# Pool-side completion wait in the scan part of the mixer phase, with the semaphore clear between pipelined blocks

A Trainium2 kernel in raw Bass, reviewed for correctness before it was run.

## The reference

~~~python
import numpy as np
import jax
import jax.numpy as jnp
def _softmax(x, axis=-1):
    return jax.nn.softmax(x, axis=axis)
def _gelu(x):
    return jax.nn.gelu(x, approximate=True)
def _silu(x):
    return jax.nn.silu(x)
def _sigmoid(x):
    return jax.nn.sigmoid(x)
def _layernorm(x, axis=-1, eps=1e-05):
    m = jnp.mean(x, axis=axis, keepdims=True)
    v = jnp.var(x, axis=axis, keepdims=True)
    return (x - m) / jnp.sqrt(v + eps)
def _scatter_add(tgt, idx, src, axis=0):
    return tgt.at[idx].add(src)
def _segment_sum(src, seg, n):
    return jax.ops.segment_sum(src, seg, n)
kernel_name = 'mk_macaron_d2_jaxref_r8_7e9cab'
def setup_inputs(seed: int=0):
    np.random.seed(seed)
    _w = jnp.asarray
    def _L0_attn_setup():
        import jax, jax.numpy as jnp
        import numpy as np
        HEADS = 16
        KV_HEADS = 8
        DIMS = 64
        IN_DIMS = 128
        B, S = (2, 256)
        def rope(x):
            seq_len, dim = (x.shape[-2], x.shape[-1])
            thetas = 1.0 / 1250 ** (jnp.arange(0, dim, 2) / dim)
            ang = jnp.arange(1, seq_len + 1)[:, None] * thetas[None, :]
            cos, sin = (jnp.cos(ang), jnp.sin(ang))
            xe, xo = (x[..., ::2], x[..., 1::2])
            real = xe * cos - xo * sin
            imag = xe * sin + xo * cos
            return jnp.stack([real, imag], axis=-1).reshape(x.shape)
        key = jax.random.key(seed)
        k1, k2, k3, k4, k5 = jax.random.split(key, 5)
        q = jax.random.normal(k1, (B, S, IN_DIMS), dtype=jnp.float32)
        sd = 1.0 / np.sqrt(IN_DIMS)
        Wq = jax.random.normal(k2, (IN_DIMS, HEADS * DIMS), dtype=jnp.float32) * sd
        Wk = jax.random.normal(k3, (IN_DIMS, KV_HEADS * DIMS), dtype=jnp.float32) * sd
        Wv = jax.random.normal(k4, (IN_DIMS, KV_HEADS * DIMS), dtype=jnp.float32) * sd
        Wo = jax.random.normal(k5, (HEADS * DIMS, IN_DIMS), dtype=jnp.float32) / np.sqrt(HEADS * DIMS)
        return {'q': q, 'Wq': Wq, 'Wk': Wk, 'Wv': Wv, 'Wo': Wo}
    _L0_attn_in = _L0_attn_setup()
    def _L0_ffn_setup():
        import jax, jax.numpy as jnp
        import numpy as np
        INPUT_SIZE = 128
        OUTPUT_SIZE = 128
        key = jax.random.key(seed)
        kx, kt, kp, ktn, kpn = jax.random.split(key, 5)
        x = jax.random.normal(kx, (8, 256, INPUT_SIZE), dtype=jnp.float32)
        theta = jax.random.normal(kt, (INPUT_SIZE, OUTPUT_SIZE), dtype=jnp.float32) * 0.02
        phi = jax.random.normal(kp, (INPUT_SIZE, OUTPUT_SIZE), dtype=jnp.float32) * 0.02
        theta_noise = jax.random.normal(ktn, (INPUT_SIZE, OUTPUT_SIZE), dtype=jnp.float32) * 0.01
        phi_noise = jax.random.normal(kpn, (INPUT_SIZE, OUTPUT_SIZE), dtype=jnp.float32) * 0.01
        return {'x': x, 'theta': theta, 'phi': phi, 'theta_noise': theta_noise, 'phi_noise': phi_noise}
    _L0_ffn_in = _L0_ffn_setup()
    def _L1_attn_setup():
        import jax, jax.numpy as jnp
        import numpy as np
        D_MODEL = 128
        D_STATE = 64
        EXPAND = 2
        N_HEADS = 32
        NGROUPS = 1
        CHUNK = 128
        R = 2
        D_INNER = EXPAND * D_MODEL
        HEAD_DIM = D_INNER // N_HEADS
        BC = NGROUPS * D_STATE
        D_PROJ = D_INNER + D_INNER * R + BC * R + BC + 2 * N_HEADS + D_STATE // 2
        SCALE = (D_STATE * R) ** (-0.5)
        EPS = 1e-06
        NEG = -1e+30
        def _rms(x):
            return x * jax.lax.rsqrt(jnp.mean(x * x, axis=-1, keepdims=True) + EPS)
        def _rope(x, cos, sin):
            h = x.shape[-1] // 2
            x1, x2 = (x[..., :h], x[..., h:])
            return jnp.concatenate([x1 * cos - x2 * sin, x1 * sin + x2 * cos], axis=-1)
        key = jax.random.key(seed)
        ks = jax.random.split(key, 7)
        B, T = (2, 256)
        return {'x': jax.random.normal(ks[0], (B, T, D_MODEL), jnp.float32), 'W_in': jax.random.normal(ks[1], (D_MODEL, D_PROJ), jnp.float32) * 0.02, 'A_log': jax.random.normal(ks[2], (N_HEADS,), jnp.float32) * 0.5, 'dt_bias': jax.random.normal(ks[3], (N_HEADS,), jnp.float32) * 0.5, 'B_norm_bias': 1.0 + 0.1 * jax.random.normal(ks[4], (NGROUPS, D_STATE), jnp.float32), 'C_norm_bias': 1.0 + 0.1 * jax.random.normal(ks[5], (NGROUPS, D_STATE), jnp.float32), 'W_out': jax.random.normal(ks[6], (D_INNER, D_MODEL), jnp.float32) * 0.02}
    _L1_attn_in = _L1_attn_setup()
    def _L1_ffn_setup():
        import jax, jax.numpy as jnp
        import numpy as np
        TOP_K = 2
        key = jax.random.key(seed)
        k1, k2, k3 = jax.random.split(key, 3)
        B, S, D, E = (8, 256, 128, 8)
        x = jax.random.normal(k1, (B, S, D), dtype=jnp.float32)
        gate_w = jax.random.normal(k2, (E, D), dtype=jnp.float32) * (1.0 / np.sqrt(D))
        gate_b = jnp.zeros((E,), dtype=jnp.float32)
        expert_w = jax.random.normal(k3, (E, D, D), dtype=jnp.float32) * (1.0 / np.sqrt(D))
        expert_b = jnp.zeros((E, D), dtype=jnp.float32)
        return {'x': x, 'gate_w': gate_w, 'gate_b': gate_b, 'expert_w': expert_w, 'expert_b': expert_b}
    _L1_ffn_in = _L1_ffn_setup()
    _d = {'L0_attn_q': _L0_attn_in['q'], 'L0_attn_Wq': _L0_attn_in['Wq'], 'L0_attn_Wk': _L0_attn_in['Wk'], 'L0_attn_Wv': _L0_attn_in['Wv'], 'L0_attn_Wo': _L0_attn_in['Wo'], 'L0_ffn_theta': _L0_ffn_in['theta'], 'L0_ffn_phi': _L0_ffn_in['phi'], 'L0_ffn_theta_noise': _L0_ffn_in['theta_noise'], 'L0_ffn_phi_noise': _L0_ffn_in['phi_noise'], 'L1_attn_W_in': _L1_attn_in['W_in'], 'L1_attn_A_log': _L1_attn_in['A_log'], 'L1_attn_dt_bias': _L1_attn_in['dt_bias'], 'L1_attn_B_norm_bias': _L1_attn_in['B_norm_bias'], 'L1_attn_C_norm_bias': _L1_attn_in['C_norm_bias'], 'L1_attn_W_out': _L1_attn_in['W_out'], 'L1_ffn_gate_w': _L1_ffn_in['gate_w'], 'L1_ffn_gate_b': _L1_ffn_in['gate_b'], 'L1_ffn_expert_w': _L1_ffn_in['expert_w'], 'L1_ffn_expert_b': _L1_ffn_in['expert_b']}
    _x0 = _d['L0_attn_q']
    _d['L0_attn_q'] = jax.random.normal(jax.random.fold_in(jax.random.key(seed), 1), (16, 512, 128), dtype=_x0.dtype)
    del _x0
    return _d
def reference(L0_attn_q, L0_attn_Wq, L0_attn_Wk, L0_attn_Wv, L0_attn_Wo, L0_ffn_theta, L0_ffn_phi, L0_ffn_theta_noise, L0_ffn_phi_noise, L1_attn_W_in, L1_attn_A_log, L1_attn_dt_bias, L1_attn_B_norm_bias, L1_attn_C_norm_bias, L1_attn_W_out, L1_ffn_gate_w, L1_ffn_gate_b, L1_ffn_expert_w, L1_ffn_expert_b):
    def _L0_attn_ref(q, Wq, Wk, Wv, Wo):
        import jax, jax.numpy as jnp
        import numpy as np
        HEADS = 16
        KV_HEADS = 8
        DIMS = 64
        IN_DIMS = 128
        B, S = (2, 256)
        def rope(x):
            seq_len, dim = (x.shape[-2], x.shape[-1])
            thetas = 1.0 / 1250 ** (jnp.arange(0, dim, 2) / dim)
            ang = jnp.arange(1, seq_len + 1)[:, None] * thetas[None, :]
            cos, sin = (jnp.cos(ang), jnp.sin(ang))
            xe, xo = (x[..., ::2], x[..., 1::2])
            real = xe * cos - xo * sin
            imag = xe * sin + xo * cos
            return jnp.stack([real, imag], axis=-1).reshape(x.shape)
        batch, seq_len, in_dims = q.shape
        kv = q
        xq = rope(q @ Wq)
        xk = rope(kv @ Wk)
        xv = kv @ Wv
        xk = jnp.repeat(xk, 2, axis=-1)
        xv = jnp.repeat(xv, 2, axis=-1)
        xq = xq.reshape(batch, seq_len, HEADS, DIMS).transpose(0, 2, 1, 3)
        xk = xk.reshape(batch, seq_len, HEADS, DIMS).transpose(0, 2, 3, 1)
        xv = xv.reshape(batch, seq_len, HEADS, DIMS).transpose(0, 2, 1, 3)
        scale = (DIMS / HEADS) ** (-0.5)
        scores = jax.nn.softmax(xq @ xk * scale, axis=-1)
        out = (scores @ xv).transpose(0, 2, 1, 3).reshape(batch, seq_len, -1)
        return out @ Wo
    def _L0_ffn_ref(x, theta, phi, theta_noise, phi_noise):
        import jax, jax.numpy as jnp
        import numpy as np
        INPUT_SIZE = 128
        OUTPUT_SIZE = 128
        real = jnp.einsum('bti,io->bto', x, jnp.cos(theta + theta_noise))
        imag = jnp.einsum('bti,io->bto', x, jnp.sin(phi + phi_noise))
        return jnp.sqrt(real * real + imag * imag)
    def _L1_attn_ref(x, W_in, A_log, dt_bias, B_norm_bias, C_norm_bias, W_out):
        import jax, jax.numpy as jnp
        import numpy as np
        D_MODEL = 128
        D_STATE = 64
        EXPAND = 2
        N_HEADS = 32
        NGROUPS = 1
        CHUNK = 128
        R = 2
        D_INNER = EXPAND * D_MODEL
        HEAD_DIM = D_INNER // N_HEADS
        BC = NGROUPS * D_STATE
        D_PROJ = D_INNER + D_INNER * R + BC * R + BC + 2 * N_HEADS + D_STATE // 2
        SCALE = (D_STATE * R) ** (-0.5)
        EPS = 1e-06
        NEG = -1e+30
        def _rms(x):
            return x * jax.lax.rsqrt(jnp.mean(x * x, axis=-1, keepdims=True) + EPS)
        def _rope(x, cos, sin):
            h = x.shape[-1] // 2
            x1, x2 = (x[..., :h], x[..., h:])
            return jnp.concatenate([x1 * cos - x2 * sin, x1 * sin + x2 * cos], axis=-1)
        B, T, _ = x.shape
        L = CHUNK
        NC = T // L
        G, H, N, P = (NGROUPS, N_HEADS, D_STATE, HEAD_DIM)
        E = H // G
        proj = x @ W_in
        o = 0
        z = proj[..., :D_INNER]
        o = D_INNER
        x_raw = proj[..., o:o + D_INNER * R]
        o += D_INNER * R
        Bm = proj[..., o:o + BC * R]
        o += BC * R
        Cm = proj[..., o:o + BC]
        o += BC
        dt_raw = proj[..., o:o + H]
        o += H
        lam_raw = proj[..., o:o + H]
        o += H
        theta = proj[..., o:]
        x_raw = jax.nn.silu(x_raw)
        Bm = _rms(Bm.reshape(B, T, G, R, N)) * B_norm_bias[:, None, :]
        Cm = _rms(Cm.reshape(B, T, G, N)) * C_norm_bias
        A = -jnp.exp(A_log)
        dt = jnp.clip(jax.nn.softplus(dt_raw + dt_bias), 0.0001, 0.5)
        ang = -jnp.cumsum(jnp.mean(dt, axis=-1, keepdims=True) * theta, axis=1)
        cos, sin = (jnp.cos(ang), jnp.sin(ang))
        Cr = _rope(Cm, cos[:, :, None, :], sin[:, :, None, :])
        Br = _rope(Bm, cos[:, :, None, None, :], sin[:, :, None, None, :])
        xh = x_raw.reshape(B, T, H, R, P)
        log_dA = dt * A
        alpha = jnp.exp(log_dA)
        lam = jax.nn.sigmoid(lam_raw)
        xg = (lam * dt)[..., None, None] * xh
        x_prev = jnp.pad(xh, ((0, 0), (1, 0), (0, 0), (0, 0), (0, 0)))[:, :T]
        xb = ((1.0 - lam) * dt * alpha)[..., None, None] * x_prev
        Bb = jnp.pad(Br, ((0, 0), (1, 0), (0, 0), (0, 0), (0, 0)))[:, :T]
        def ch(a):
            return a.reshape(B, NC, L, *a.shape[2:])
        cum = jnp.cumsum(ch(log_dA), axis=2)
        mask = jnp.tril(jnp.ones((L, L), bool))
        diff = cum[:, :, :, None, :] - cum[:, :, None, :, :]
        dmat = jnp.exp(jnp.where(mask[None, None, :, :, None], diff, NEG))
        Cc = ch(Cr)
        Bgc, Bbc = (ch(Br), ch(Bb))
        xgc = ch(xg).reshape(B, NC, L, G, E, R, P)
        xbc = ch(xb).reshape(B, NC, L, G, E, R, P)
        sg = jnp.einsum('bclgn,bcmgrn->bclmgr', Cc, Bgc) * SCALE
        sb = jnp.einsum('bclgn,bcmgrn->bclmgr', Cc, Bbc) * SCALE
        dg = dmat.reshape(B, NC, L, L, G, E)
        y_intra = jnp.einsum('bclmgr,bclmge,bcmgerp->bclgep', sg, dg, xgc) + jnp.einsum('bclmgr,bclmge,bcmgerp->bclgep', sb, dg, xbc)
        dec_end = jnp.exp(cum[:, :, -1:, :] - cum).reshape(B, NC, L, G, E)
        st = (jnp.einsum('bclge,bclgrn,bclgerp->bcgenp', dec_end, Bgc, xgc) + jnp.einsum('bclge,bclgrn,bclgerp->bcgenp', dec_end, Bbc, xbc)).reshape(B, NC, H, N, P)
        cdec = jnp.exp(cum[:, :, -1, :])
        def step(S, inp):
            cd, s = inp
            return (cd[..., None, None] * S + s, S)
        _, Sprev = jax.lax.scan(step, jnp.zeros((B, H, N, P), x.dtype), (jnp.moveaxis(cdec, 1, 0), jnp.moveaxis(st, 1, 0)))
        Sprev = jnp.moveaxis(Sprev, 0, 1).reshape(B, NC, G, E, N, P)
        dec_in = jnp.exp(cum).reshape(B, NC, L, G, E)
        y_inter = SCALE * jnp.einsum('bclgn,bclge,bcgenp->bclgep', Cc, dec_in, Sprev)
        y = (y_intra + y_inter).reshape(B, T, D_INNER)
        y = _rms(y * jax.nn.silu(z))
        return y @ W_out
    def _L1_ffn_ref(x, gate_w, gate_b, expert_w, expert_b):
        import jax, jax.numpy as jnp
        import numpy as np
        TOP_K = 2
        gate = jnp.einsum('bsd,ed->bse', x, gate_w) + gate_b
        _, idx = jax.lax.top_k(gate, TOP_K)
        E = gate_w.shape[0]
        flat_idx = idx.reshape(-1)
        counts = jnp.zeros((E,), dtype=x.dtype).at[flat_idx].add(1.0)
        expert_out = jax.nn.relu(jnp.einsum('bsd,ehd->bseh', x, expert_w) + expert_b)
        total = flat_idx.size
        out = jnp.einsum('bseh,e->bsh', expert_out, counts) / total
        return out
    x = L0_attn_q
    x = x + 0.5 * _L0_ffn_ref(_layernorm(x, axis=-1), L0_ffn_theta, L0_ffn_phi, L0_ffn_theta_noise, L0_ffn_phi_noise)
    x = x + _L0_attn_ref(_layernorm(x, axis=-1), L0_attn_Wq, L0_attn_Wk, L0_attn_Wv, L0_attn_Wo)
    x = x + 0.5 * _L0_ffn_ref(_layernorm(x, axis=-1), L0_ffn_theta, L0_ffn_phi, L0_ffn_theta_noise, L0_ffn_phi_noise)
    x = x + 0.5 * _L1_ffn_ref(_layernorm(x, axis=-1), L1_ffn_gate_w, L1_ffn_gate_b, L1_ffn_expert_w, L1_ffn_expert_b)
    x = x + _L1_attn_ref(_layernorm(x, axis=-1), L1_attn_W_in, L1_attn_A_log, L1_attn_dt_bias, L1_attn_B_norm_bias, L1_attn_C_norm_bias, L1_attn_W_out)
    x = x + 0.5 * _L1_ffn_ref(_layernorm(x, axis=-1), L1_ffn_gate_w, L1_ffn_gate_b, L1_ffn_expert_w, L1_ffn_expert_b)
    return x
_drawn_inputs = setup_inputs
def setup_inputs(seed=0):
    import zlib
    import numpy as np
    out = dict(_drawn_inputs(seed))
    spreads = {'L1_ffn_gate_b': (0.0, 0.659), 'L1_ffn_expert_b': (0.0, 0.428)}
    factors = {'L0_ffn_theta': 8.0, 'L0_ffn_theta_noise': 8.0, 'L1_ffn_gate_w': 4.741}
    for name, (base, spread) in spreads.items():
        noise = np.random.default_rng([zlib.crc32(name.encode()), seed]).standard_normal(out[name].shape)
        drawn = base * np.exp(spread * noise) if base else spread * noise
        out[name] = jnp.asarray(drawn.astype(out[name].dtype))
    for name, factor in factors.items():
        out[name] = (out[name] * factor).astype(out[name].dtype)
    return out
~~~

## The kernel before

This version failed with a semaphore race:

~~~text
SemaphoreRace: Pool (I-8369) clears semaphore 193:m_rms from 1 to 0 but is not ordered after these increments of it, which may then land after it:
  Pool (I-8199) (incremented it to 1)
~~~

Parts that the change does not touch are left out, as marked.

~~~python
from contextlib import ExitStack
import numpy as np
import concourse.bass as bass
from concourse import mybir
F32 = mybir.dt.float32
F16 = mybir.dt.float16
U32 = mybir.dt.uint32
ALU = mybir.AluOpType
ACT = mybir.ActivationFunctionType
AX = mybir.AxisListType.X
P = 128
BATCH, SEQ, D = 16, 512, 128
NT = SEQ // P
HEADS, KVD, DH = 16, 512, 32
NG = 4
EXPERTS, TOPK = 8, 2
LN_EPS = 1e-5
STK = 3 * DH + 1
ATT_SCALE = float((64 / 16) ** -0.5)
def rope_tables():
    pos = np.arange(1, SEQ + 1, dtype=np.float32)
    def angles(dim):
# ... lines 23 to 43 left out
def attention_phase(nc, q_in, x3_out, w, cnt_acc):
    with ExitStack() as ctx:
        def sb(name, shape, dt=F32):
            return ctx.enter_context(nc.sbuf_tensor(name, shape, dt))
# ... lines 48 to 81 left out
        ps = ctx.enter_context(nc.psum_tensor("ps", [P, 8, 512], F32))
# ... lines 83 to 85 left out
        S = {n: ctx.enter_context(nc.semaphore("a_" + n)) for n in names}
# ... lines 87 to 96 left out
        AT = {"stats1": 0, "aggr1": 2, "xn1": 5, "turn1": 8, "evac1": 9, "ffn": 11, "squares": 13,
# ... lines 98 to 103 left out
        def iteration(i, par, new, mid, att, old, prefetch):
# ... lines 105 to 113 left out
            with nc.Block(no_gpsimd_drain=True) as block:
# ... lines 115 to 321 left out
                @block.gpsimd
                def _(pool):
                    g = nc.gpsimd
                    def reciprocal_deviations(lap):
                        pool.wait_ge(S["var"], lap)
                        g.tensor_tensor(rstd[:, a0:b0], veps[:, a0:b0], w["minus_half"][:, a0:b0],
                                        ALU.pow).then_inc(S["rstd"], 1)
                    if new or old:
                        reciprocal_deviations(1)
                        for k in range(nt // 2):
                            pool.wait_ge(S["sq"], k + 1)
                            t = tiles[2 * k]
                            g.tensor_tensor(hh[:, t:t + 2, :], sq[:, k % 2, :, 0, :], sq[:, k % 2, :, 1, :],
# ... lines 335 to 338 left out
                    if new:
                        for p in range(2 * NG):
                            pool.wait_ge(S["hi"], p + 1)
                            g.tensor_tensor(lo[:, par, p // NG, p % NG, :], rot[:, p % 2, :],
                                            hi[:, par, p // NG, p % NG, :], ALU.subtract).then_inc(S["lo"], 1)
                        pool.wait_ge(S["lo"], 2 * NG)
                @block.tensor
                def _(pe):
# ... lines 347 to 495 left out
TWO_PI_HI = 6.28125
TWO_PI_LO = float(2 * np.pi - 6.28125)
ROUND = 1.5 * 2.0 ** 23
# ... lines 499 to 505 left out
def consts_p1():
    return {
        "rope": rope_tables(),
        "ident": np.eye(P, dtype=np.float32),
        "iota": np.tile(np.arange(EXPERTS, dtype=np.float32), (P, NT, 1)),
# ... lines 511 to 525 left out
def load_layer0(nc, ctx, ins, cnt_acc):
    sb = lambda name, shape, dt=F32: ctx.enter_context(nc.sbuf_tensor(name, shape, dt))
# ... lines 528 to 531 left out
    with ExitStack() as tmp:
        sbt = lambda name, shape: tmp.enter_context(nc.sbuf_tensor(name, shape, F32))
        wo2, ang, red, k = sbt("wo2", [P, NG, 2, D]), sbt("ang", [P, 4, D]), sbt("red", [P, 2, D]), sbt("kk", [P, 2, D])
        loaded, vd, sn = (tmp.enter_context(nc.semaphore("l_" + n)) for n in ("loaded", "dve", "sin"))
# ... lines 536 to 566 left out
N_STATE, R, HP, M_HEADS = 64, 2, 8, 32
D_INNER = M_HEADS * HP
BLK = 32
RMS_EPS = 1e-6
STATE_SCALE = float((N_STATE * R) ** -0.5)
CLAMP = 85.0
DT_MIN, DT_MAX = 1e-4, 0.5
# ... lines 574 to 605 left out
def load_layer1(nc, ctx, ins):
    sb = lambda name, shape: ctx.enter_context(nc.sbuf_tensor(name, shape, F32))
# ... lines 608 to 616 left out
    with ExitStack() as tmp:
        loaded, vd, ex = (tmp.enter_context(nc.semaphore("k_" + n)) for n in ("loaded", "dve", "exp"))
# ... lines 619 to 637 left out
def expert_weights(nc, tag, w, cnt_acc, ew):
    with ExitStack() as tmp:
        share = tmp.enter_context(nc.sbuf_tensor(tag + "share", [P, EXPERTS], F32))
        pc = tmp.enter_context(nc.psum_tensor(tag + "pc", [P, NT * TOPK * EXPERTS], F32))
        counted, vd = (tmp.enter_context(nc.semaphore(tag + n)) for n in ("counted", "dve"))
# ... lines 643 to 665 left out
MIXER_AT = {
# ... lines 667 to 672 left out
def mixer_phase(nc, x_in, x_out, w, ew, cnt_acc):
    with ExitStack() as ctx:
        def sb(name, shape, dt=F32):
            return ctx.enter_context(nc.sbuf_tensor("m_" + name, shape, dt))
# ... lines 677 to 705 left out
        yz, yy = sb("yz", [P, 2, NT, D_INNER]), sb("yy", [P, D_INNER])
        ms, rms, yzT = sb("ms", [P, NT]), sb("rms", [P, 2, NT]), sb("yzT", [P, NT, 2, P])
        gl, g8 = sb("gl", [P, NT, EXPERTS]), sb("g8", [P, NT, 8])
        gix, gif = sb("gix", [P, NT, 8], U32), sb("gif", [P, NT, TOPK])
        onehot = sb("onehot", [P, NT, TOPK, EXPERTS])
        ps = ctx.enter_context(nc.psum_tensor("m_ps", [P, 8, 512], F32))
        names = ("x_in", "x_out", "dve", "pool", "act", "var", "rstd", "xn", "xT", "xnT", "ex", "relu", "ex_v",
                 "added", "sum", "y", "kept", "pr_x", "pr_z", "ev_x", "ev_z", "ev_th", "u", "soft", "dtl",
                 "beta", "prep_ps", "sq", "ms_bc", "bcn", "ang", "sin", "mid", "wgt", "dec", "rp_p", "br",
                 "bt_ps", "bt", "g_ps", "gs", "gt", "xv_v", "xv_p", "ymm", "y_read", "st_mm", "state", "yz",
                 "ms", "rms", "yzT_ps", "yzT", "th_ps", "wo", "y2", "var2", "rstd2", "xn2", "xT2", "xnT2", "gate",
                 "gate_read")
        S = {n: ctx.enter_context(nc.semaphore("m_" + n)) for n in names}
        nums = sorted(s.num for s in S.values())
        assert nums[-1] - nums[0] + 1 == len(nums)
        AT = MIXER_AT
        SLOTS = 1 + max(max(a) if isinstance(a, tuple) else a for a in AT.values())
        def iteration(i, par, ffn, prep, scan, tail, prefetch):
            pp = 1 - par
            with nc.Block(no_gpsimd_drain=True) as block:
# ... lines 726 to 739 left out
                def _(dve):
# ... lines 741 to 878 left out
                        dve.wait_ge(S["yz"], t + 1)
                        n = mark(v.tensor_tensor_reduce(yy[:, :], yz[:, par, t, :], yz[:, par, t, :], 1.0, 0.0,
                                                        ALU.mult, ALU.add, ms[:, t:t + 1]))
                        if t == NT - 1:
                            dve.wait_ge(S["dve"], n)
                            v.tensor_scalar(ms[:, :], ms[:, :], 1.0 / D_INNER, RMS_EPS, ALU.mult,
                                            ALU.add).then_inc(S["ms"], 1)
                    for q in range(SLOTS):
                        if tail:
                            if q == AT["out"]:
                                dve.wait_ge(S["wo"], 1)
                                for t in range(NT):
                                    v.scalar_tensor_tensor(y2[:, t, :], ps[:, 5, P * t:P * t + P],
                                                           rms[:, pp, t:t + 1], ykeep[:, pp, t, :],
                                                           ALU.mult, ALU.add).then_inc(S["y2"], 1)
                                dve.wait_ge(S["y2"], NT)
                                statistics(y2, 1, S["var2"])
                            if q == AT["xn_gate"]:
                                dve.wait_ge(S["rstd2"], 1)
                                normalise(y2, 1, S["xn2"])
                            if q == AT["gate"]:
                                dve.wait_ge(S["gate"], 1)
                                v.tensor_tensor(gl[:, :, :], ps[:, 5, 0:NT * EXPERTS].rearrange(
                                    "p (t e) -> p t e", t=NT), w["gate_b"][:, :, :], ALU.add).then_inc(S["gate_read"], 1)
                            if q == AT["top"]:
                                dve.wait_ge(S["gate_read"], 1)
                                top_two(v, dve, S["dve"], mark, gl, g8, gix, gif)
                                count_choices(v, dve, S["dve"], mark, gif, onehot, w, cnt_acc)
                        if scan:
                            if q in AT["variants"]:
                                variants(AT["variants"].index(q))
                            if q in AT["outputs"]:
                                read_outputs(AT["outputs"].index(q))
                                sum_outputs(AT["outputs"].index(q))
                        if ffn:
                            if q == AT["stats"]:
                                statistics(x, 0, S["var"])
                            if q == AT["xn"]:
                                dve.wait_ge(S["rstd"], 1)
                                normalise(x, 0, S["xn"])
                            if q in AT["experts"] and AT["experts"].index(q) % 2 == 0:
                                expert(AT["experts"].index(q))
                            if q == AT["y"]:
                                dve.wait_ge(S["sum"], 1)
                                if prep:
                                    dve.wait_ge(S["kept"], 1)
                                v.tensor_tensor(y[:, :, :], x[:, :, :], ps[:, 2, :].rearrange(
                                    "p (t d) -> p t d", t=NT), ALU.add).then_inc(S["y"], 1)
                                dve.wait_ge(S["y"], 1)
                                statistics(y, 0, S["var"])
                            if q == AT["xn2"]:
                                dve.wait_ge(S["rstd"], 2)
                                normalise(y, 0, S["xn"])
                        if prep:
                            if q == AT["shift"]:
                                shift_dt()
                            if q == AT["steps"]:
                                steps()
                            if q == AT["angles"]:
                                angles()
                            if q == AT["weights"]:
                                source_weights()
                            if q == AT["rotate"]:
                                rotate()
                            if q == AT["bt"]:
                                diagonal()
                            if q == AT["scores"]:
                                mask_scores()
                @block.scalar
                def _(act):
                    a = nc.scalar
                    def evacuate(t):
                        act.wait_ge(S["pr_x"], t + 1)
                        a.activation(xr[:, pp, t].rearrange("p h r q -> p (h r q)"), ps[:, 3, :],
                                     ACT.Silu).then_inc(S["ev_x"], 1)
                        act.wait_ge(S["pr_z"], t + 1)
                        a.activation(zs[:, pp, t, :], ps[:, 4, 0:256], ACT.Silu)
                        a.copy(bcdl[:, t, :], ps[:, 4, 256:512]).then_inc(S["ev_z"], 1)
                    def turn(lap):
                        act.wait_ge(S["xT"], lap)
                        if lap == 2 and prep:
                            act.wait_ge(S["ev_z"], NT)
                        a.copy(xnT[:, lap - 1, :], ps[:, 2, :]).then_inc(S["xnT"], 1)
                    for q in range(SLOTS):
                        if tail:
                            if q in AT["turn_yz"]:
                                k = AT["turn_yz"].index(q)
                                act.wait_ge(S["yzT_ps"], k + 1)
                                a.copy(yzT[:, 2 * k:2 * k + 2], ps[:, 5, :].rearrange(
                                    "p (t c m) -> p t c m", t=2, c=2)).then_inc(S["yzT"], 1)
                            if q == AT["turn_gate"]:
                                act.wait_ge(S["xT2"], 1)
                                a.copy(xnT[:, 2, :], ps[:, 5, :]).then_inc(S["xnT2"], 1)
                        if ffn:
                            if q == AT["turn"]:
                                turn(1)
                            if q in AT["experts"] and AT["experts"].index(q) % 2:
                                e = AT["experts"].index(q)
                                act.wait_ge(S["ex"], e + 1)
                                a.activation(rl[:, e // 2, :], ps[:, 1, :], ACT.Relu,
                                             bias=ew["posb"][:, e:e + 1]).then_inc(S["relu"], 1)
                            if q == AT["turn2"]:
                                turn(2)
                        if prep:
                            if q in AT["project"]:
                                evacuate(AT["project"].index(q))
                            if q == AT["shift"]:
                                act.wait_ge(S["ev_z"], NT)
                                a.activation(sqb[:, :, :, :], bc, ACT.Square).then_inc(S["sq"], 1)
                            if q == AT["soft"]:
                                a.activation(lam[:, :, :], lam_raw, ACT.Exp, scale=-1.0)
                                act.wait_ge(S["u"], 1)
                                a.activation(dt[:, :, :], t_dt[:, :, :], ACT.Exp).then_inc(S["act"], 1)
                                act.wait_ge(S["act"], 1)
                                a.activation(dt[:, :, :], dt[:, :, :], ACT.Ln, bias=1.0).then_inc(S["soft"], 1)
                            if q == AT["rates"]:
                                act.wait_ge(S["th_ps"], 1)
                                a.copy(th[:, :, :], ps[:, 5, 0:NT * M_HEADS].rearrange(
                                    "p (t h) -> p t h", t=NT)).then_inc(S["ev_th"], 1)
                            if q == AT["angles"]:
                                act.wait_ge(S["prep_ps"], 1)
                                act.wait_ge(S["mid"], 1)
                                a.activation(dec[:, pp, 0], mid[:, 0], ACT.Exp)
                                a.activation(dec[:, pp, 8], mid[:, 1], ACT.Exp, scale=-1.0)
                                a.activation(dec[:, pp, 1:4].rearrange("p c t h -> p (c t h)"), ps[:, 3, 128:512], ACT.Exp)
                                a.activation(dec[:, pp, 4:8].rearrange("p c t h -> p (c t h)"), ps[:, 4, :],
                                             ACT.Exp).then_inc(S["dec"], 1)
                                act.wait_ge(S["ang"], 1)
                                a.activation(sc[:, :].rearrange("p c t h -> p (c t h)"),
                                             ang[:, :].rearrange("p c t h -> p (c t h)"), ACT.Sin).then_inc(S["sin"], 1)
                            if q == AT["bt"]:
                                act.wait_ge(S["bt_ps"], 1)
                                for k in range(2):
                                    ins = a.copy(bt[:, pp, 2 * k:2 * k + 2], ps[:, 3 + k, :].rearrange(
                                        "p (t c m) -> p t c m", t=2, c=2))
                                ins.then_inc(S["bt"], 1)
                            if q == AT["scores"]:
                                act.wait_ge(S["g_ps"], 1)
                                for r in range(R):
                                    a.copy(gt[:, pp, :, r, :], ps[:, 3 + r, :].rearrange(
                                        "p (a m) -> p a m", a=4)).then_inc(S["gt"], 1)
                @block.gpsimd
                def _(pool):
                    g, done = nc.gpsimd, [0]
                    def wait(ins):
                        done[0] += 1
                        ins.then_inc(S["pool"], 1)
                        pool.wait_ge(S["pool"], done[0])
                    def rsqrt(dst, src, n, ready):
                        g.tensor_tensor(dst, src, w["minus_half"][:, 0:n], ALU.pow).then_inc(ready, 1)
                    half = N_STATE // 2
                    for q in range(SLOTS):
                        if tail:
                            if q == AT["out"]:
                                pool.wait_ge(S["var2"], 1)
                                rsqrt(rstd[:, 1, :], veps[:, 1, :], NT, S["rstd2"])
                        if scan:
                            if q in AT["variants"]:
                                t = AT["variants"].index(q)
                                if t >= 2:
                                    pool.wait_ge(S["ymm"], t - 1)
                                    pool.wait_ge(S["st_mm"], t - 1)
                                    pool.wait_ge(S["yz"], t - 1)
                                for c in (REF1 + 2, REF_END, 5):
                                    if c == REF_END and t == NT - 1:
                                        continue
                                    ins = g.tensor_tensor(
                                        xv[:, t % 2, c].rearrange("p h r q -> p h (r q)"),
                                        xr[:, par, t].rearrange("p h r q -> p h (r q)"),
                                        coef[:, par, c, t, :].rearrange("p (h o) -> p h o", o=1).to_broadcast(
                                            [P, M_HEADS, R * HP]), ALU.mult)
                                ins.then_inc(S["xv_p"], 1)
                            if q == AT["outputs"][-1]:
                                pool.wait_ge(S["ms"], 1)
                                rsqrt(rms[:, par, :], ms[:, :], NT, S["rms"])
                        if ffn:
                            if q == AT["stats"]:
                                pool.wait_ge(S["var"], 1)
                                rsqrt(rstd[:, 0, :], veps[:, 0, :], NT, S["rstd"])
                            if q in AT["experts"] and AT["experts"].index(q) % 4 == 3:
                                n = AT["experts"].index(q) // 2
                                pool.wait_ge(S["relu"], n + 1)
                                g.tensor_tensor(rl[:, n - 1, :], rl[:, n - 1, :], rl[:, n, :], ALU.add).then_inc(S["added"], 1)
                                if n == 3:
                                    pool.wait_ge(S["added"], 2)
                                    g.tensor_tensor(rl[:, 0, :], rl[:, 0, :], rl[:, 2, :], ALU.add).then_inc(S["added"], 1)
                            if q == AT["y"]:
                                pool.wait_ge(S["var"], 2)
                                rsqrt(rstd[:, 0, :], veps[:, 0, :], NT, S["rstd"])
                        if prep:
                            if q == AT["keep"]:
                                if tail:
                                    pool.wait_ge(S["y2"], NT)
                                g.tensor_copy(ykeep[:, pp], y[:, :, :]).then_inc(S["kept"], 1)
                            if q == AT["shift"]:
                                pool.wait_ge(S["ms_bc"], 1)
                                wait(g.tensor_tensor(rbc[:, :], rbc[:, :], w["minus_half"][:, 0:NT * 3], ALU.pow))
                                wait(g.tensor_tensor(bcn[:, :, :, :],
                                                     bc, rbc4, ALU.mult))
                            if q == AT["soft"]:
                                g.tensor_tensor(bcn[:, :, :, :].rearrange("p t c n -> p t (c n)"),
                                                bcn[:, :, :, :].rearrange("p t c n -> p t (c n)"),
                                                w["bc_bias"][:, :, :].rearrange("p (o c) n -> p o (c n)", o=1).to_broadcast(
                                                    [P, NT, 3 * N_STATE]), ALU.mult).then_inc(S["bcn"], 1)
                            if q == AT["rotate"]:
                                pool.wait_ge(S["bcn"], 1)
                                pool.wait_ge(S["sin"], 1)
                                for c, (s0, k) in enumerate(((0, 0), (half, 1))):
                                    wait(g.tensor_tensor(rp[:, 2 + c], bcn[:, :, :, s0:s0 + half],
                                                         sc[:, k].rearrange("p t (o n) -> p t o n", o=1).to_broadcast(
                                                             [P, NT, 3, half]), ALU.mult))
                                g.tensor_tensor(br[:, pp, :, 0:3, half:], rp[:, 2], rp[:, 3], ALU.add).then_inc(S["rp_p"], 1)
                @block.tensor
                def _(pe):
                    mm = nc.tensor.matmul
                    def transposes(src, bank, ready):
                        for t in range(NT):
                            ins = nc.tensor.transpose(ps[:, bank, P * t:P * t + P], src[:, t, :], w["ident"][:, :])
                        ins.then_inc(ready, 1)
                    def project(t):
                        xs = xnT[:, 1, P * t:P * t + P]
                        if t:
                            pe.wait_ge(S["ev_x"], t)
                        mm(ps[:, 3, :], xs, w["w_in"][:, 0:512], start=True, stop=True).then_inc(S["pr_x"], 1)
                        if t:
                            pe.wait_ge(S["ev_z"], t)
                        mm(ps[:, 4, :], xs, w["w_in"][:, 512:1024], start=True, stop=True).then_inc(S["pr_z"], 1)
                    def rates():
                        if tail:
                            pe.wait_ge(S["gate_read"], 1)
                        for t in range(NT):
                            ins = mm(ps[:, 5, M_HEADS * t:M_HEADS * t + M_HEADS], xnT[:, 1, P * t:P * t + P],
                                     w["w_in"][:, 1024:1056], start=True, stop=True)
                        ins.then_inc(S["th_ps"], 1)
                    def sums():
                        pe.wait_ge(S["dtl"], 1)
                        pe.wait_ge(S["ev_z"], NT)
                        mm(ps[:, 5, 128:256], w["moves"][:, 0, :], th[:, :, :], start=True, stop=False, skip_group_check=True)
                        for s in range(1, NT):
                            mm(ps[:, 5, 128 + 32 * s:256], w["moves"][:, 1, :], th[:, 0:NT - s, :], start=False,
                               stop=s == NT - 1, skip_group_check=True)
                        for c in range(8):
                            mm(ps[:, 3 + c // 4, P * (c % 4):P * (c % 4) + P], w["sums"][:, c, :], lda[:, :, :],
                               start=True, stop=True)
                        pe.wait_ge(S["beta"], 1)
                        mm(ps[:, 5, 256:384], w["moves"][:, 2, :], bet[:, :, :], start=True, stop=False, skip_group_check=True)
                        mm(ps[:, 5, 256:352], w["moves"][:, 3, :], bet[:, 1:NT, :], start=False, stop=True,
                           skip_group_check=True).then_inc(S["prep_ps"], 1)
                    def turn_bc():
                        pe.wait_ge(S["br"], 1)
                        pe.wait_ge(S["dec"], 1)
                        for t in range(NT):
                            for c in range(2):
                                o = 256 * (t % 2) + P * c
                                ins = nc.tensor.transpose(ps[:, 3 + t // 2, o:o + P],
                                                          br[:, pp, t, 2 * c:2 * c + 2, :].rearrange("p c n -> p (c n)"),
                                                          w["ident"][:, :])
                        ins.then_inc(S["bt_ps"], 1)
                    def bc_scores():
                        pe.wait_ge(S["bt"], 1)
                        for t in range(NT):
                            for r in range(R):
                                n = slice(N_STATE * r, N_STATE * r + N_STATE)
                                ins = mm(ps[:, 3 + r, P * t:P * t + P], bt[n, pp, t, 0, :], bt[n, pp, t, 1, :],
                                         start=True, stop=True)
                        ins.then_inc(S["g_ps"], 1)
                    def chunk(t):
                        pe.wait_ge(S["xv_v"], t + 1)
                        if t:
                            pe.wait_ge(S["y_read"], t)
                            pe.wait_ge(S["state"], t)
                        for r in range(R):
                            mm(ps[:, 6, 0:256], gs[:, par, t, r, :], xv[:, t % 2, MID, :, r, :],
                               start=r == 0, stop=r == R - 1, skip_group_check=True)
                        pe.wait_ge(S["xv_p"], t + 1)
                        for r in range(R):
                            if r == 0:
                                ins = mm(ps[0:BLK, 6, 256:512], zero[:, :], xv[0:BLK, t % 2, 5, :, 0, :],
                                         start=True, stop=True, skip_group_check=True)
                            for blk in range(1, P // BLK):
                                rows, src = slice(BLK * blk, BLK * blk + BLK), slice(0, BLK * blk)
                                ins = mm(ps[rows, 6, 256:512], gt[src, par, t, r, rows], xv[src, t % 2, blk, :, r, :],
                                         start=r == 0, stop=r == R - 1, skip_group_check=True)
                        if t:
                            ins = mm(ps[:, 7, 0:256], bt[0:N_STATE, par, t, 1, :], state[:, :, :],
                                     start=True, stop=True, skip_group_check=True)
                        ins.then_inc(S["ymm"], 1)
                        if t < NT - 1:
                            for r in range(R):
                                ins = mm(ps[0:N_STATE, 7, 256:512], br[:, par, t, r, :], xv[:, t % 2, REF_END, :, r, :],
                                         start=r == 0, stop=r == R - 1, skip_group_check=True)
                            ins.then_inc(S["st_mm"], 1)
                    for q in range(SLOTS):
                        if tail:
                            if q in AT["turn_yz"]:
                                k = AT["turn_yz"].index(q)
                                if k:
                                    pe.wait_ge(S["yzT"], 1)
                                for t in range(2):
                                    for c in range(2):
                                        o = 256 * t + P * c
                                        ins = nc.tensor.transpose(ps[:, 5, o:o + P], yz[:, pp, 2 * k + t, P * c:P * c + P],
                                                                  w["ident"][:, :])
                                ins.then_inc(S["yzT_ps"], 1)
                            if q == AT["wo"]:
                                pe.wait_ge(S["yzT"], 2)
                                for t in range(NT):
                                    for c in range(2):
                                        ins = mm(ps[:, 5, P * t:P * t + P], yzT[:, t, c, :], w["w_out"][:, c, :],
                                                 start=c == 0, stop=c == 1)
                                ins.then_inc(S["wo"], 1)
                            if q == AT["turn_gate"]:
                                pe.wait_ge(S["xn2"], 1)
                                transposes(xn[:, 1], 5, S["xT2"])
                            if q == AT["gate"]:
                                pe.wait_ge(S["xnT2"], 1)
                                for t in range(NT):
                                    ins = mm(ps[:, 5, EXPERTS * t:EXPERTS * t + EXPERTS], xnT[:, 2, P * t:P * t + P],
                                             w["gwT"][:, :], start=True, stop=True)
                                ins.then_inc(S["gate"], 1)
                        if scan:
                            if q in AT["chunks"]:
                                chunk(AT["chunks"].index(q))
                        if ffn:
                            if q == AT["turn"]:
                                pe.wait_ge(S["xn"], 1)
                                transposes(xn[:, 0], 2, S["xT"])
                            if q in AT["experts"]:
                                e = AT["experts"].index(q)
                                if e == 0:
                                    pe.wait_ge(S["xnT"], 1)
                                if e >= 2:
                                    pe.wait_ge(S["relu" if e % 2 else "ex_v"], e // 2)
                                mm(ps[:, e % 2, :], ew["w"][:, e, :], xnT[:, 0, :], start=True, stop=True).then_inc(S["ex"], 1)
                            if q == AT["sum"]:
                                pe.wait_ge(S["ex_v"], EXPERTS // 2)
                                for t in range(NT):
                                    mm(ps[:, 2, P * t:P * t + P], acc[:, 1, P * t:P * t + P], w["ident"][:, :],
                                       start=t == 0, stop=False, skip_group_check=True)
                                pe.wait_ge(S["added"], 3)
                                for t in range(NT):
                                    ins = mm(ps[:, 2, P * t:P * t + P], rl[:, 0, P * t:P * t + P], w["ident"][:, :],
                                             start=False, stop=True, skip_group_check=True)
                                ins.then_inc(S["sum"], 1)
                            if q == AT["turn2"]:
                                pe.wait_ge(S["xn"], 2)
                                transposes(xn[:, 0], 2, S["xT"])
                        if prep:
                            if q in AT["project"]:
                                project(AT["project"].index(q))
                            if q == AT["rates"]:
# ... lines 1230 to 1257 left out
def last_ffn_phase(nc, x_in, x_out, w, ew):
    GROUP = 4
    with ExitStack() as ctx:
        def sb(name, shape, dt=F32):
            return ctx.enter_context(nc.sbuf_tensor("f_" + name, shape, dt))
# ... lines 1263 to 1267 left out
        ps = ctx.enter_context(nc.psum_tensor("f_ps", [P, 8, 512], F32))
        names = ("x_in", "x_out", "dve", "var", "rstd", "xn", "xT", "xnT", "ex", "ex_read", "sum", "y")
        S = {n: ctx.enter_context(nc.semaphore("f_" + n)) for n in names}
        nums = sorted(s.num for s in S.values())
        assert nums[-1] - nums[0] + 1 == len(nums)
        def group(i, prefetch):
            with nc.Block(no_gpsimd_drain=True) as block:
# ... lines 1275 to 1328 left out
                @block.gpsimd
                def _(pool):
                    g = nc.gpsimd
                    for u in range(GROUP):
                        pool.wait_ge(S["var"], u + 1)
                        g.tensor_tensor(rstd[:, u % 2, :], veps[:, u % 2, :], w["minus_half"][:, 0:NT],
                                        ALU.pow).then_inc(S["rstd"], 1)
                        pool.wait_ge(S["rstd"], u + 1)
                        if u >= 2:
                            pool.wait_ge(S["xT"], u - 1)
                        for t in range(NT):
                            ins = g.tensor_scalar(xn[:, u % 2, t, :], x[:, u, t, :], mv[:, u % 2, t, 0:1],
# ... lines 1341 to 1394 left out
INS = ["q", "wq", "wk", "wv", "wo", "angles", "gwT", "gate_b", "rope", "ident", "iota",
       "w_in", "w_out", "a_log", "dt_bias", "bc_bias", "ew", "eb", "sums", "moves", "masks"]
def build(nc, ins, out):
    x3 = nc.dram_tensor("x3", (BATCH, SEQ, D), F32, kind="Internal").ap()
    x5 = nc.dram_tensor("x5", (BATCH, SEQ, D), F32, kind="Internal").ap()
    with ExitStack() as ctx:
        sb = lambda name, shape: ctx.enter_context(nc.sbuf_tensor(name, shape, F32))
# ... lines 1402 to 1412 left out
def kernel(**inputs):
# ... lines 1414 to 1420 left out
    for name in INS:
        a = _np.ascontiguousarray(given[name])
        arrays[f"in_{name}"] = a
        aps[name] = nc.dram_tensor(f"in_{name}", a.shape, _mybir.dt.from_np(a.dtype), kind="ExternalInput").ap()
    out = nc.dram_tensor("out_0", (BATCH, SEQ, D), F32, kind="ExternalOutput").ap()
# ... lines 1426 to 1429 left out
~~~

## The change

The mixer phase runs as a software pipeline of blocks that skip the Pool drain, and its semaphores are cleared between iterations. The change makes Pool wait for its own reciprocal-root-mean-square operation at the end of the scan, so that the increment of `m_rms` has landed before Pool clears it. The same wait settles the write of `rms[:, par, :]` before the next iteration's tail reads it.

~~~diff
--- before.py
+++ after.py
@@ -1050,8 +1050,9 @@
                                 ins.then_inc(S["xv_p"], 1)
                             if q == AT["outputs"][-1]:
                                 pool.wait_ge(S["ms"], 1)
                                 rsqrt(rms[:, par, :], ms[:, :], NT, S["rms"])
+                                pool.wait_ge(S["rms"], 1)
                         if ffn:
                             if q == AT["stats"]:
                                 pool.wait_ge(S["var"], 1)
                                 rsqrt(rstd[:, 0, :], veps[:, 0, :], NT, S["rstd"])
~~~

## The check

The check is the build for the chip, then a run in the instruction-level simulator with its race detector on. The run must end, and the outputs must be finite and agree with the reference within bounds. The ways it can end:

A. it passes
B. a data race: two accesses to the same memory (SBUF, PSUM or DRAM) that nothing orders, a PSUM bank conflict among them
C. a semaphore race: a wait that different increments can meet, or an increment or clear that is not ordered with a wait and can change what the wait sees
D. deadlock or hang: instructions wait on each other for ever, whether the build finds the cycle, the simulator stops, or the run times out
E. NaN or inf turns up in an output or on the way
F. wrong values: finite, but they differ from the reference by more than the check allows
G. a read of memory that was never written or still holds another tile's data, or an access out of bounds
H. the build refuses the kernel: no space, an operand or instruction that the hardware rules do not allow, or a check of the builder such as low-precision accumulation
I. the chip stops the program with an error

## The review, before the run

**The reported race.** In the scan, `rsqrt(rms[:, par, :], ms[:, :], NT, S["rms"])` increments `rms` once per iteration. No engine waited on it: the only reader, DVE at `AT["out"]`, runs one block later and relies on the block boundary. With `no_gpsimd_drain=True` that boundary does not wait for Pool's datapath. The clear could therefore overtake the increment.

The new `pool.wait_ge(S["rms"], 1)` runs on the clearing engine and needs exactly the one increment made. Nothing else increments `rms`. The order is now increment, wait, clear.

**Data behind it.** The scan writes `rms[:, par]`, and the next iteration's tail reads `rms[:, pp]`, the same half after the parity flip. The write is complete before Pool leaves the block. The read of `ms` is complete too, so the next scan may overwrite `ms`.

**Deadlock.** Pool waits on an operation already issued, whose input wait `S["ms"]` is met by DVE in the same slot. No later instruction is needed, so no cycle arises.

**Other Pool increments, which can fail the same way:**
- `rstd`: 1 and 2, waited by DVE at `xn` and `xn2`.
- `added`: one at e=3 and two at e=7, total 3. PE waits `S["added"], 3`.
- `xv_p`: four, and PE's `chunk(t)` waits `t + 1` up to 4.
- `rstd2`: one, waited by DVE at `xn_gate`.
- `pool`: every increment is waited at once by `wait`.
- `bcn`: waited by Pool itself at `rotate`.
- `rp_p`: its waiter is in omitted DVE code. PE reads Pool's part of `br` behind `S["br"]`, so DVE should wait for it.
- `kept`: DVE waits only under `if ffn` and `if prep`.

**The doubtful place is `kept`.** If the pipeline drains with a prep iteration and no ffn, Pool still increments `kept` and DVE does not wait. Pool also executes `wait(...)` at `shift` and `rotate`. One engine's compute instructions complete in order; the GPSIMD page says each Q7 core finishes its share of one instruction before starting the next, and completion needs all eight. A later waited Pool instruction therefore covers `kept`, provided `AT["keep"]` precedes the last of those waits. The table is omitted. `keep` must come before `y`, and `rotate` needs the angles and sine, so an early `keep` is very likely. The same chain orders the `ykeep` write.

**Tail.** If the reported failure was in the first scanning iteration, the tail had not yet run under this clear.
- Bank 5: `turn_yz` waits `yzT`, and `wo` waits `yzT` 2. `turn_gate` waits `xn2`, which follows DVE's reads. `gate` waits `xnT2`, and `rates` waits `gate_read` when there is a tail. PE, ACT and DVE accesses alternate.
- `ykeep[:, pp]` is overwritten only after `S["y2"], NT`.
- `yz` and `rms` are split by parity, and `xnT[:, 2]` and `xn[:, 1]` belong to the tail.
- Pool's wait on `var2` is met in the same slot after `wo`, so no cycle is visible.

**Other phases.** In trips with `new`, attention already ends its Pool work with `pool.wait_ge(S["lo"], 2 * NG)`. In the last FFN, Pool waits on `rstd` itself; `xn` should be waited by PE in omitted lines.

**Numerics, shapes, space.** The change adds no arithmetic, buffer or operand. `ALU.pow` with `minus_half` is unchanged. The shown zero-region matmuls are consistent: chunk's `zero` matmul initialises rows 0 to 31 of bank 6's second half, and its `blk` groups use separate rows. Accuracy against the reference cannot be established from the visible parts.

**Least trust:** pipeline drain iterations, chiefly `kept`, and the omitted store and clear code for `x_out`.

A 66%, B 7%, C 13%, D 3%, E 2%, F 6%, G 1%, H 1%, I 1%.

Forecast: A

## The result

The version passed the check.

## Why

**The added wait.** The earlier version stopped with "Pool (I-8369) clears semaphore 193:m_rms from 1 to 0 but is not ordered after these increments of it", and the one increment named is Pool's own I-8199. The two versions differ by one line, `pool.wait_ge(S["rms"], 1)`, and the second passes. That pair of runs decides the main point: the report came from the lack of any ordering between that increment and the clear.

**Why program order was not enough.** The increment is attached to the datapath instruction, `g.tensor_tensor(dst, src, w["minus_half"][:, 0:n], ALU.pow).then_inc(ready, 1)`, and lands when that instruction completes. The block is opened with `nc.Block(no_gpsimd_drain=True)`. The message shows that the detector does not take Pool's later position in its own stream as proof that the earlier instruction has finished. The visible reader of `rms`, DVE at `AT["out"]`, waits on `S["wo"]` and comes in the next trip.

**Counts.** `AT["outputs"][-1]` is one slot, so each trip with `scan` makes one increment. The message shows the clear taking the value from 1 to 0. A threshold of 1 therefore means exactly the increment of the current trip.

**No hang.** In code order, the `pow` is issued first and the wait stands directly behind it. The `pow` needs only `S["ms"]`, which DVE raises after the last tile's statistics, at `t == NT - 1`. Nothing after the new line has to run first.

**The data.** The write to `rms[:, par, :]` is complete before Pool goes on, and the next trip's tail reads `rms[:, pp, t:t + 1]`. How the end of the block carries that to DVE lies in lines left out. The pass shows that no race was reported on it.

**The other Pool increments.** For these a wait of their own is visible:
- `rstd` is waited by DVE at 1 and at 2.
- `added` is waited by PE at 3, after one increment at `n == 1` and two at `n == 3`.
- `xv_p` is waited by PE up to 4.
- `rstd2` is waited by DVE at 1.
- `bcn` is waited by Pool at 1.
- `pool` is waited inside the helper `wait`.

The visible wait on `kept` stands under `if ffn` and `if prep`. No wait on `rp_p` is visible. No race was reported for either.

**Slips that would break it (not run).**
- The wait above the `rsqrt` call would stop Pool before it issues the only increment.
- The same line at the level of `if scan:`, outside the slot test, would stop Pool at the first slot, before that increment.
- A threshold of 2 could never be met in one trip.
- A wait for `S["rms"]` only in DVE's tail would come after the clear, when the increment it is meant for is gone.
- A wait for `S["ms"]` again would prove only that the input was ready.

**Not settled.** The evidence does not say which trip gave I-8199, or whether later waited Pool work covers `rms` in trips with `prep`. It does not say which line orders `kept` in a trip with `prep` and without `ffn`, if such a trip exists. The pass also gives no error figure, only that the values lie within the bounds.

## On a chip

The Trainium skill's "GPSIMD Engine Reference" says that the completion of a Pool instruction gates what waits on its semaphore and does not hold back the next Pool instruction, so the added completion wait is the kind of ordering a chip needs; no chip run is shown. The accuracy of `Exp`, `Ln`, `Silu` and `Sin` on the chip stays open, since "ScalarE: Activation LUTs" reports spline results that are not exact in fp32, and nothing shown says whether the simulator models them.

## The review in hindsight

The forecast was right. The step that decided it was noting that the wait "runs on the clearing engine and needs exactly the one increment made", then going through every other Pool increment for a waiter. That second pass matters because the same clear could have failed on another semaphore.

One step is weaker than it reads. For `kept`, the review argued that a "later waited Pool instruction therefore covers `kept`", from in-order completion and a guess about slots. It marked the slot table as omitted, which is fair, but the guess is not a line that closes the point. The pass shows that no race was reported on `kept`; it does not show that this argument is the reason.

It was sound to separate the semaphore from the data behind it and to check that `rms[:, par]` and `rms[:, pp]` are the same half across two trips.

## What to carry to other kernels

Where a block leaves out an engine's drain and semaphores are cleared between trips, list every increment that engine makes and find a wait that is ordered before the clear. For an increment attached to a datapath instruction, a clear later in the same engine's stream does not count by itself, as the earlier run shows. When a consumer sits in the next trip, its wait cannot protect the clear between them. Check then for a wait or an explicit drain that is ordered before the clear, here the wait on the clearing engine, behind the producer and with the full count of the trip, and check that any other wait on that semaphore is ordered before the clear.
